# A change to a kernel

A Trainium2 kernel in Tile for eight cores. Each change is traced through the code before it is run; then its result is given, and at the end why.

## The inputs

From the reference program:

~~~python
kernel_name = 'mk_early_fusion_d1_tok_img768_r4_aaea8b'
~~~

The reference program's inputs, by name, type and shape, before any split over the cores:

~~~text
x: bfloat16 [8, 3, 96, 96]
txt: bfloat16 [8, 128, 192]
L0_tok_proj_w: bfloat16 [192, 768]
L0_tok_proj_b: bfloat16 [192]
L0_tok_pos_embed: bfloat16 [1, 36, 192]
L0_attn_e: bfloat16 [2, 512, 192]
L0_attn_p: bfloat16 [2, 512, 192]
L0_attn_ln_w: bfloat16 [192]
L0_attn_W_qk: bfloat16 [12, 192]
L0_attn_W_o: bfloat16 [192, 2304]
L0_attn_wte: bfloat16 [50257, 192]
L0_ffn_ln_w: bfloat16 [192]
L0_ffn_w_router: bfloat16 [192, 16]
L0_ffn_wi: bfloat16 [16, 192, 768]
L0_ffn_wo: bfloat16 [16, 768, 192]
~~~

## The kernel

This version passes the check below.

~~~python
import math
import concourse.bass as bass
from concourse import mybir
C8 = ("core_a", "core_b", "hbm")
BF = mybir.dt.bfloat16
F16 = mybir.dt.float16
F32 = mybir.dt.float32
ALU = mybir.AluOpType
ACTF = mybir.ActivationFunctionType
AX = mybir.AxisListType.X
E = 192
H = 12
NEXP = 16
V = 50257
NW = 9408
G8 = [list(range(8))]
EPS1, EPS2 = 1e-5, 1e-6
def input_shard_spec():
    return {
        "x": (C8, None, None, None),
        "txt": (C8, None, None),
        "L0_attn_W_o": (None, C8),
        "L0_attn_wte": (None, C8),
        "L0_ffn_wi": (C8, None, None),
        "L0_ffn_wo": (C8, None, None),
    }
def kernel(tc, ins, outs):
    nc = tc.nc
    out = outs[0]
    V_, A_, P_, T_, S_ = nc.vector, nc.scalar, nc.gpsimd, nc.tensor, nc.sync
    with tc.sbuf_pool(name="sb", bufs=1) as sb, tc.psum_pool(name="pw_", bufs=3) as pw_, tc.psum_pool(name="ps_", bufs=3) as ps_, tc.psum_pool(name="pa_", bufs=2) as pa_:
        ms = tc.manual_schedule()
        ms.__enter__()
        def st(shape, dt, name):
            return sb.tile(shape, dt, name=name)
        def ps(shape, dt, name, tag="w"):
            return {"w": pw_, "s": ps_, "a": pa_}[tag].tile(shape, dt, name=name, tag=tag)
        wsrc = st([128, 480], BF, "wsrc")
        def warm(n, tag="s"):
            junk = ps([128, 480], F32, "junk", tag)
            for i in range(n):
                T_.matmul(junk[:], ones[:], wsrc[:], start=True, stop=True)
        xs = st([48, 6, 96], BF, "xs")
        H_b = st([128, E], BF, "hb")
        rows = st([13, E], BF, "rows")
        rows_f = st([1, E], BF, "rows_f")
        pw = st([96, 2, 768], BF, "pw")
        wo_n = st([96, 2, 288], BF, "wo_n")
        pos = st([36, E], BF, "pos")
        pb = st([1, E], BF, "pb")
        rt = st([96, 2, NEXP], BF, "rt")
        lnf_row = st([128, E], BF, "lnf_row")
        def xload(q, c):
            q.dma_start(out=xs[16 * c : 16 * c + 16], in_=ins["x"][0, c].rearrange("(h q) w -> q h w", q=16))
        wte = ins["L0_attn_wte"][:].rearrange("r c -> (r c)")
        wt = st([128, NW], BF, "wt")
        wtv = wte[0 : 128 * NW].rearrange("(p f) -> p f", p=128)
        NWC = [0, 2400, 4800, 7200, NW]
        def wload(i):
            return S_.dma_start(out=wt[:, NWC[i] : NWC[i + 1]], in_=wtv[:, NWC[i] : NWC[i + 1]])
        xload(S_, 0)
        xload(A_, 1)
        xload(S_, 2)
        P_.dma_start(out=rows[0:12, :], in_=ins["L0_attn_W_qk"][:, :])
        A_.dma_start(out=pw[:], in_=ins["L0_tok_proj_w"][:].rearrange("(j p) d -> p j d", p=96))
        S_.dma_start(out=H_b[:], in_=ins["txt"][0])
        A_.preload_act_table_set("natural_log_exp_and_others")
        P_.dma_start(out=rows[12:13, :], in_=ins["L0_attn_ln_w"][:].unsqueeze(0))
        S_.dma_start(out=wo_n[:], in_=ins["L0_attn_W_o"][:].rearrange("(j p) d -> p j d", p=96))
        wload(0)
        wload(1)
        ones = st([128, 128], BF, "ones")
        V_.memset(ones[:], 1.0)
        V_.memset(wsrc[:], 0.0)
        warm(7)
        ident = st([128, 128], BF, "ident")
        P_.affine_select(ident[:], ones[:], pattern=[[-1, 128]], compare_op=ALU.is_equal, fill=0.0, base=0, channel_multiplier=1)
        epsc = st([128, 3], F32, "epsc")
        for i, v in enumerate((1e-10 / (1 + EPS1), 1e-5, 1e-11 / (1 + EPS2))):
            V_.memset(epsc[:, i : i + 1], v)
        zeros = st([128, 128], BF, "zeros")
        V_.memset(zeros[:], 0.0)
        mask = st([128, 128], BF, "mask")
        P_.affine_select(mask[:], zeros[:], pattern=[[-1, 128]], compare_op=ALU.is_ge, fill=-1e30, base=0, channel_multiplier=1)
        nreg = st([128, 2], F32, "nreg")
        P_.iota(nreg[:], pattern=[[36, 2]], base=1, channel_multiplier=1, allow_small_or_imprecise_dtypes=True)
        V_.reciprocal(nreg[:], nreg[:])
        P_.dma_start(out=pos[:], in_=ins["L0_tok_pos_embed"][0])
        P_.dma_start(out=pb[:], in_=ins["L0_tok_proj_b"][:].unsqueeze(0))
        P_.dma_start(out=rows_f[:], in_=ins["L0_ffn_ln_w"][:].unsqueeze(0))
        P_.dma_start(out=rt[:], in_=ins["L0_ffn_w_router"][:].rearrange("(k p) e -> p k e", p=96))
        P_.dma_start(out=lnf_row[:], in_=ins["L0_ffn_ln_w"][:].partition_broadcast(128))
        cols = st([96, 2, 13], F32, "cols")
        w2 = st([96, 2, H], F32, "w2")
        lnAs = st([96, 2], F32, "lnAs")
        def small_rows(part):
            if part == 0:
                rps = small_rows.t = ps([96, 2, 14], BF, "rps")
                for k in range(2):
                    T_.transpose(rps[:, k, 0:13], rows[:, k * 96 : k * 96 + 96], ident[0:13, 0:13])
                return
            V_.tensor_copy(cols[:], small_rows.t[:, :, 0:13])
            V_.tensor_mul(w2[:], cols[:, :, 0:H], cols[:, :, 12:13].to_broadcast([96, 2, H]))
            A_.activation(w2[:], w2[:], ACTF.Square, scale=float((1.0 / math.sqrt(E)) ** 0.5 * (1 + EPS1) ** -0.5))
            V_.tensor_scalar(lnAs[:], cols[:, :, 12], float((1 + EPS1) ** -0.5), None, ALU.mult)
        xhT = st([96, 2, 164], BF, "xhT")
        vT = st([96, 2, 164], BF, "vT")
        qw = st([96, 2, H, 164], BF, "qw")
        def stats(src, n, dst, name):
            s6 = st([128, 6], F32, "s6" + name)
            V_.bn_stats(s6[0:n], src)
            V_.bn_aggr(dst, s6[0:n])
        ln = {}
        def ln_stats(c, n, src):
            mv = st([128, 2], F32, f"mv{c}")
            stats(src, n, mv[0:n], f"a{c}")
            rs = st([128, 1], F32, f"rs{c}")
            A_.activation(rs[0:n], mv[0:n, 1:2], ACTF.Ln, bias=epsc[0:n, 0:1])
            A_.activation(rs[0:n], rs[0:n], ACTF.Exp, scale=-0.5)
            ln[c] = (mv, rs)
        def ln_norm(c, n, src):
            mv, rs = ln[c]
            xh = ln[c] = st([128, E], BF, f"xh{c}")
            V_.tensor_scalar(xh[0:n], src, mv[0:n, 0:1], rs[0:n], ALU.subtract, ALU.mult)
        def ln_trans(c, n):
            xh = ln[c]
            xtp = ps([96, 2, 128], BF, "xtp")
            for k in range(2):
                T_.transpose(xtp[:, k, 0:n], xh[0:n, k * 96 : k * 96 + 96], ident[0:n, 0:n])
            ln[c] = xtp
        def ln_evac(c, n):
            lo, hi = (36, 164) if c else (0, 36)
            V_.tensor_copy(xhT[:, :, lo:hi], ln[c][:, :, 0:n])
        def make_vT(c, n):
            xtp = ln[c]
            lo, hi = (36, 164) if c else (0, 36)
            for k in range(2):
                A_.mul(vT[:, k, lo:hi], xtp[:, k, 0:n], lnAs[:, k : k + 1])
        def make_qw(lo, hi, hs, eng=V_):
            nh = hs.stop - hs.start
            eng.tensor_tensor(
                qw[:, :, hs, lo:hi],
                xhT[:, :, lo:hi].unsqueeze(2).to_broadcast([96, 2, nh, hi - lo]),
                w2[:, :, hs].unsqueeze(3).to_broadcast([96, 2, nh, hi - lo]),
                ALU.mult,
            )
        xp = st([48, 576], BF, "xp")
        xpv = xp[:].rearrange("p (w h v) -> p w h v", w=16, h=6)
        V_.tensor_copy(xpv[:], xs[:].rearrange("p h (v w) -> p w h v", w=16))
        small_rows(0)
        xT = st([96, 2, 4, 36], BF, "xT")
        xps = ps([96, 2, 4, 3, 12], F32, "xps")
        for hf in range(2):
            for th in range(3):
                T_.matmul(xps[:, hf, :, th, :].rearrange("p f c -> p c f"), xp[:, th * 192 + hf * 96 : th * 192 + hf * 96 + 96], ident[0:48, 0:48], start=True, stop=True)
        for hf in range(2):
            (V_.tensor_copy if hf else A_.copy)(
                xT[:, hf].rearrange("p d (c r) -> p d c r", r=3),
                xps[:, hf].rearrange("p f t c -> p (f t) c").rearrange("p (r d) c -> p d c r", d=4),
            )
        projT = st([96, 8, E], BF, "projT")
        pjs = []
        def projtrans(g):
            pt = ps([96, 4, E], BF, "pt")
            for c in range(4):
                for j in range(2):
                    T_.transpose(pt[:, c, j * 96 : j * 96 + 96], pw[:, j, (4 * g + c) * 96 : (4 * g + c + 1) * 96], ident[0:96, 0:96])
            pjs.append(pt)
        warm(2)
        projtrans(0)
        ln_stats(1, 128, H_b[:])
        small_rows(1)
        A_.copy(projT[:, 0:4, :], pjs[0][:])
        projtrans(1)
        warm(3)
        ln_norm(1, 128, H_b[:])
        ln_trans(1, 128)
        A_.copy(projT[:, 4:6, :], pjs[1][:, 0:2, :])
        V_.tensor_copy(projT[:, 6:8, :], pjs[1][:, 2:4, :])
        wop = ps([96, 3, E], BF, "wop")
        for m in range(3):
            for j in range(2):
                T_.transpose(wop[:, m, j * 96 : j * 96 + 96], wo_n[:, j, m * 96 : m * 96 + 96], ident[0:96, 0:96])
        hA = ps([36, E], F32, "hA", "a")
        T_.matmul(hA[:], ident[0:36, 0:36], pos[:], start=True, stop=False)
        T_.matmul(hA[:], ones[0:1, 0:36], pb[:], start=False, stop=False)
        for db in range(4):
            for hf in range(2):
                T_.matmul(hA[:], xT[:, hf, db, :], projT[:, db * 2 + hf, :], start=False, stop=(db == 3 and hf == 1))
        wol = st([96, 3 * E], BF, "wol")
        A_.copy(wol[:, 0:384], wop[:].rearrange("p m d -> p (m d)")[:, 0:384])
        ln_evac(1, 128)
        V_.tensor_copy(wol[:, 384:576], wop[:].rearrange("p m d -> p (m d)")[:, 384:576])
        make_qw(36, 164, slice(0, 3))
        ln_stats(0, 36, hA[:])
        make_vT(1, 128)
        A_.copy(wt[0:1, NWC[2] : NWC[2] + 1], wol[0:1, 0:1])
        woT = st([96, 8, 3 * E], BF, "woT")
        with tc.collective(replica_groups=G8, shared_outs=[woT[:]], sems=1) as cc:
            (recv,) = cc.sems
            inc = cc.remote_dma_broadcast_einops(woT[:], wol[:], remote_sem=recv, repeat="R p f -> S p R f")
            cc.wait_inc(recv, inc, acquire=[woT[:]])
        for i in range(2, 4):
            wload(i)
        wt2 = st([81, 24], BF, "wt2")
        S_.dma_start(out=wt2[:], in_=wte[128 * NW : V * 24].rearrange("(p f) -> p f", p=81))
        wi = st([96, 2, 2, 768], BF, "wi")
        S_.dma_start(out=wi[:], in_=ins["L0_ffn_wi"][:].rearrange("e (k p) f -> p e k f", p=96))
        wo = st([128, 2, 6, E], BF, "wo")
        S_.dma_start(out=wo[:], in_=ins["L0_ffn_wo"][:].rearrange("e (p f) d -> p e f d", p=128))
        woh = woT[:].rearrange("p r f -> p (r f)").rearrange("p (h k d) -> p h k d", h=H, k=2)
        make_qw(36, 164, slice(6, 9), P_)
        make_qw(36, 164, slice(9, 12), P_)
        make_qw(36, 164, slice(3, 6))
        ln_norm(0, 36, hA[:])
        Hh = st([128, E], F32, "Hh")
        A_.copy(Hh[0:36, :], hA[:])
        PB = st([128, H, 164], BF, "PB")
        nm = st([128, H], F32, "nm")
        lB = st([128, H], F32, "lB")
        rB = st([128, H], F32, "rB")
        sBs = {}
        def scoresB(g):
            sB = sBs[g] = ps([128, 3, 164], F32, "sB", "s")
            hs = slice(3 * g, 3 * g + 3)
            T_.matmul(sB[:, :, 36:164], ident[:], mask[:].unsqueeze(1).to_broadcast([128, 3, 128]), start=True, stop=False)
            for k in range(2):
                T_.matmul(sB[:, :, 36:164], xhT[:, k, 36:164], qw[:, k, hs, 36:164], start=False, stop=(k == 1))
        def scoresBA(g):
            hs = slice(3 * g, 3 * g + 3)
            for k in range(2):
                T_.matmul(sBs[g][:, :, 0:36], xhT[:, k, 36:164], qw[:, k, hs, 0:36], start=(k == 0), stop=(k == 1))
        def maxB(g):
            hs = slice(3 * g, 3 * g + 3)
            V_.tensor_reduce(nm[:, hs], sBs[g][:], axis=AX, op=ALU.max, negate=True)
        def expB(g):
            for i in range(3):
                h = 3 * g + i
                A_.activation(PB[:, h, :], sBs[g][:, i, :], ACTF.Exp, bias=nm[:, h : h + 1], accum_out=lB[:, h : h + 1])
        def normB(g):
            hs = slice(3 * g, 3 * g + 3)
            V_.reciprocal(rB[:, hs], lB[:, hs])
            for i in range(3):
                h = 3 * g + i
                (P_ if i == 2 else V_).tensor_scalar(PB[:, h, :], PB[:, h, :], rB[:, h : h + 1], None, ALU.mult)
        PA = st([36, H, 36], BF, "PA")
        PAn = st([36, H, 36], BF, "PAn")
        mA = st([36, H], F32, "mA")
        tA = st([36, H, 36], F32, "tA")
        lA = st([36, H], F32, "lA")
        sA_ = []
        def scoresA():
            sA = ps([36, H, 36], F32, "sA")
            sA_.append(sA)
            T_.matmul(sA[:], ident[0:36, 0:36], mask[0:36, 0:36].unsqueeze(1).to_broadcast([36, H, 36]), start=True, stop=False)
            for k in range(2):
                T_.matmul(sA[:], xhT[:, k, 0:36], qw[:, k, :, 0:36], start=False, stop=(k == 1))
        def softA0():
            V_.tensor_reduce(mA[:], sA_[0][:], axis=AX, op=ALU.max)
            V_.tensor_tensor(tA[:], sA_[0][:], mA[:].unsqueeze(2).to_broadcast([36, H, 36]), ALU.subtract)
            A_.activation(PA[:], tA[:], ACTF.Exp)
        def softA1():
            V_.tensor_reduce(lA[:], PA[:], axis=AX, op=ALU.add)
            V_.reciprocal(lA[:], lA[:])
            P_.tensor_tensor(PAn[:], PA[:], lA[:].unsqueeze(2).to_broadcast([36, H, 36]), ALU.mult)
        U = [st([36, H, E], BF, "UA"), st([128, H, E], BF, "UB")]
        ups = {}
        def makeU(c, g):
            n, lo, hi = ((36, 0, 36), (128, 36, 164))[c]
            up = ups[c, g] = ps([128, 2, E], F32, "up")
            for k in range(2):
                T_.matmul(up[0:n], vT[:, k, lo:hi], woh[:, 2 * g : 2 * g + 2, k, :], start=(k == 0), stop=(k == 1))
        def evU(c, g, act):
            n = (36, 128)[c]
            (A_.copy if act else V_.tensor_copy)(U[c][:, 2 * g : 2 * g + 2, :], ups[c, g][0:n])
        wacc = ps([128, 20, 24], F32, "wacc", "a")
        def wte_sum(i0, i1):
            for i in range(i0, i1):
                a, b = i * 480, min(NW, i * 480 + 480)
                T_.matmul(wacc[:].rearrange("p a b -> p (a b)")[:, 0 : b - a], ones[:], wt[:, a:b], start=(i == 0), stop=False)
        PTA = st([36, H, 164], BF, "PTA")
        PTB = st([128, H, 128], BF, "PTB")
        pts = {}
        def transP(g):
            ptb = ps([128, 3, 128], BF, "ptb", "s")
            for i in range(3):
                T_.transpose(ptb[:, i, :], PB[:, 3 * g + i, 36:164], ident[:])
            pta = ps([36, 3, 128], BF, "pta", "s")
            for i in range(3):
                T_.transpose(pta[:, i, :], PB[:, 3 * g + i, 0:36], ident[:])
            pts[g] = (ptb, pta)
        def evP(g, e0, e1):
            hs = slice(3 * g, 3 * g + 3)
            for e, o, i_ in ((e0, PTB[:, hs, :], pts[g][0]), (e1, PTA[:, hs, 36:164], pts[g][1])):
                (A_.copy if e else V_.tensor_copy)(o, i_[:])
        def transA():
            pta = ps([36, H, 36], BF, "ptaa", "s")
            for h in range(H):
                T_.transpose(pta[:, h, :], PAn[:, h, :], ident[0:36, 0:36])
            A_.copy(PTA[:, :, 0:36], pta[:])
        aAB = ps([128, 2, E], F32, "aAB", "a")
        def attend(g):
            for h in range(3 * g, 3 * g + 3):
                T_.matmul(aAB[:, 1, :], PTB[:, h, :], U[1][:, h, :], start=(h == 0), stop=False)
        def attendBA(g):
            for h in range(3 * g, 3 * g + 3):
                T_.matmul(aAB[:, 1, :], PTA[:, h, 36:164], U[0][:, h, :], start=False, stop=False)
        def attendA():
            for h in range(H):
                T_.matmul(aAB[0:36, 0, :], PTA[:, h, 0:36], U[0][:, h, :], start=False, stop=False)
        scoresB(0)
        wte_sum(0, 2)
        scoresB(1)
        wte_sum(2, 4)
        ln_trans(0, 36)
        ln_evac(0, 36)
        make_vT(0, 36)
        make_qw(0, 36, slice(0, 3))
        make_qw(0, 36, slice(3, 6))
        make_qw(0, 36, slice(6, 12))
        scoresB(2)
        scoresBA(0)
        maxB(0)
        expB(0)
        scoresBA(1)
        maxB(1)
        expB(1)
        scoresA()
        scoresBA(2)
        softA0()
        wte_sum(4, 6)
        makeU(1, 0)
        makeU(1, 1)
        evU(1, 0, False)
        maxB(2)
        expB(2)
        normB(0)
        scoresB(3)
        scoresBA(3)
        maxB(3)
        evU(1, 1, True)
        expB(3)
        makeU(1, 2)
        evU(1, 2, False)
        wte_sum(6, 10)
        makeU(1, 3)
        makeU(1, 4)
        softA1()
        normB(1)
        evU(1, 3, False)
        evU(1, 4, True)
        transP(0)
        makeU(1, 5)
        makeU(0, 0)
        normB(2)
        evP(0, 0, 1)
        evU(1, 5, False)
        evU(0, 0, True)
        transP(1)
        makeU(0, 1)
        normB(3)
        evP(1, 0, 1)
        evU(0, 1, False)
        wte_sum(10, 15)
        makeU(0, 2)
        makeU(0, 3)
        evU(0, 2, True)
        evU(0, 3, False)
        transA()
        transP(2)
        evP(2, 0, 1)
        wte_sum(15, 20)
        T_.matmul(wacc[:, 0, :], ones[0:81, :], wt2[:], start=False, stop=True)
        makeU(0, 4)
        makeU(0, 5)
        evU(0, 4, True)
        evU(0, 5, False)
        tri = st([128, 128], BF, "tri")
        P_.affine_select(tri[:], ones[:], pattern=[[1, 128]], compare_op=ALU.is_ge, fill=0.0, base=0, channel_multiplier=-1)
        iota = st([128, 512], F16, "iota")
        P_.iota(iota[:], pattern=[[1, 512]], base=0, channel_multiplier=0, allow_small_or_imprecise_dtypes=True)
        tab = st([1, 8, 2], F16, "tab")
        P_.iota(tab[:], pattern=[[32, 8], [256, 2]], base=-1, channel_multiplier=0, allow_small_or_imprecise_dtypes=True)
        thr = st([128, 2, 2, 8, 2], F32, "thr")
        P_.iota(thr[:], pattern=[[32, 2], [0, 2], [32, 8], [256, 2]], base=32, channel_multiplier=0, allow_small_or_imprecise_dtypes=True)
        thr = thr[:].rearrange("p i c a b -> p i c (a b)")
        onesh = st([1, 128], F16, "onesh")
        P_.memset(onesh[:], 1.0)
        identh = st([128, 128], F16, "identh")
        P_.tensor_copy(identh[:], ident[:])
        jrow = st([1, 64], F16, "jrow")
        P_.iota(jrow[:].rearrange("o (a b c) -> o a b c", a=16, b=2), pattern=[[1, 16], [256, 2], [16, 2]], base=0, channel_multiplier=0, allow_small_or_imprecise_dtypes=True)
        iR = st([64, 8], F32, "iR")
        P_.iota(iR[:], pattern=[[32, 8]], base=0, channel_multiplier=0, allow_small_or_imprecise_dtypes=True)
        sel = st([128, 2, 2, 82], BF, "sel")
        P_.memset(sel[:], 1.0)
        for c, off in ((0, 0), (1, 36)):
            P_.affine_select(sel[:, c], sel[:, c], pattern=[[-1, 2], [-2, 82]], compare_op=ALU.is_equal, fill=0.0, base=off, channel_multiplier=1)
        mv = st([128, 2, 2], F32, "mvb")
        P_.memset(mv[:], 1.0)
        hc = st([128, 2, E], BF, "hc")
        P_.memset(hc[:, 0, :], 0.0)
        jps = ps([64, 1], F32, "jps")
        T_.matmul(jps[:], jrow[:], onesh[0:1, 0:1], start=True, stop=True)
        jv = st([64, 8], F32, "jv")
        V_.tensor_scalar(jv[:], iR[:], jps[:, 0:1], None, ALU.add)
        lfp = ps([96, 2], F32, "lfp")
        for k in range(2):
            T_.matmul(lfp[:, k : k + 1], rows_f[:, k * 96 : k * 96 + 96], ones[0:1, 0:1], start=True, stop=True)
        lnF_ = st([96, 2], F32, "lnF")
        V_.tensor_copy(lnF_[:], lfp[:])
        lnF = [lnF_[:, k : k + 1] for k in range(2)]
        rts = st([96, 2, NEXP], BF, "rts")
        for k in range(2):
            V_.tensor_scalar(rts[:, k, :], rt[:, k, :], lnF[k], None, ALU.mult)
        lnFs = st([96, 2], F32, "lnFs")
        V_.tensor_scalar(lnFs[:], lnF_[:], float((1 + EPS2) ** -0.5), None, ALU.mult)
        P_.tensor_scalar(lnf_row[:], lnf_row[:], float((1 + EPS2) ** -0.5), None, ALU.mult)
        av = st([128, 24], F32, "av")
        V_.tensor_reduce(av[:], wacc[:].rearrange("p a b -> p b a"), axis=AX, op=ALU.add)
        avb = st([128, 24], BF, "avb")
        V_.tensor_scalar(avb[:], av[:], -1.0 / V, None, ALU.mult)
        avg = st([128, 8, 24], BF, "avg")
        with tc.collective(replica_groups=G8, shared_outs=[avg[:]], sems=1) as cc:
            (recv,) = cc.sems
            inc = cc.remote_dma_broadcast_einops(avg[:], avb[:], remote_sem=recv, repeat="R p f -> S p R f")
            cc.wait_inc(recv, inc, acquire=[avg[:]])
        attend(0)
        attend(1)
        transP(3)
        evP(3, 0, 1)
        attend(2)
        attendBA(0)
        attendBA(1)
        attendBA(2)
        attendA()
        attend(3)
        avp = ps([96, 2], F32, "avp")
        for k in range(2):
            T_.matmul(avp[:, k : k + 1], avg[0:1].rearrange("p r f -> p (r f)")[:, k * 96 : k * 96 + 96], ones[0:1, 0:1], start=True, stop=True)
        avc = st([96, 2], BF, "avc")
        V_.tensor_copy(avc[:], avp[:])
        crp = ps([1, 2, E], F32, "crp")
        for g in range(6):
            for k in range(2):
                T_.matmul(crp[:], avc[:, k : k + 1], woh[:, 2 * g : 2 * g + 2, k, :], start=(g == 0 and k == 0), stop=(g == 5 and k == 1))
        cr = st([1, 2, E], BF, "cr")
        V_.tensor_copy(cr[:], crp[:])
        attendBA(3)
        for i in range(2):
            T_.matmul(aAB[0:36, 0, :], ones[0:1, 0:36], cr[:, i, :], start=False, stop=False)
        for i in range(2):
            T_.matmul(aAB[:, 1, :], ones[0:1, :], cr[:, i, :], start=False, stop=(i == 1))
        h2 = st([128, 2, E], F32, "h2")
        warm(6)
        cs = ((1, 128, H_b[:]), (0, 36, Hh[0:36, :]))
        for c, n, src in cs:
            V_.scalar_tensor_tensor(h2[0:n, c, :], aAB[0:n, c, :], nreg[0:n, c : c + 1], src, ALU.mult, ALU.add)
        s6 = st([128, 2, 6], F32, "s6")
        for c, n, _ in cs:
            V_.bn_stats(s6[0:n, c, :], h2[0:n, c, :])
        for c, n, _ in cs:
            V_.bn_aggr(mv[0:n, c, :], s6[0:n, c, :])
        for c, n, _ in cs:
            V_.tensor_scalar(hc[0:n, c, :], h2[0:n, c, :], mv[0:n, c, 0:1], None, ALU.subtract)
        rr = st([128, 2, 2], F32, "rr")
        nzp = ps([96, 2, 256], BF, "nzp")
        nzT = st([96, 2, 256], BF, "nzT")
        for k in range(2):
            for c in (1, 0):
                T_.transpose(nzp[:, k, c * 128 : c * 128 + 128], hc[:, c, k * 96 : k * 96 + 96], ident[:])
            (V_.tensor_copy, A_.copy)[k](nzT[:, k, :], nzp[:, k, :])
        warm(1)
        for i in range(2):
            A_.activation(rr[:, i, :], mv[:, :, 1], ACTF.Ln, bias=epsc[:, i + 1 : i + 2])
        A_.activation(rr[:], rr[:], ACTF.Exp, scale=-0.5)
        lg = ps([128, 2, NEXP], F32, "lg")
        for c in range(2):
            for k in range(2):
                T_.matmul(lg[:, c, :], nzT[:, k, c * 128 : c * 128 + 128], rts[:, k, :], start=(k == 0), stop=(k == 1))
        warm(2)
        mx = st([128, 2], F32, "mx")
        V_.tensor_reduce(mx[:], lg[:], axis=AX, op=ALU.max)
        mxb = mx[:].unsqueeze(2).to_broadcast([128, 2, NEXP])
        oh = st([128, 2, NEXP], BF, "oh")
        V_.tensor_tensor(oh[:], lg[:], mxb, ALU.is_equal)
        ls = st([128, 2, NEXP], F32, "ls")
        V_.tensor_tensor(ls[:], lg[:], mxb, ALU.subtract)
        p = st([128, 2], F32, "p")
        for c in range(2):
            A_.activation(ls[:, c, :], ls[:, c, :], ACTF.Exp, scale=rr[:, 1, c : c + 1], accum_out=p[:, c : c + 1])
        prp = ps([128, 2, NEXP], F32, "prp")
        tabr = tab[:].rearrange("o a b -> o (a b)")
        T_.matmul(prp[:], onesh[:], tabr.unsqueeze(1).to_broadcast([1, 2, NEXP]), start=True, stop=False)
        T_.matmul(prp[:, 0, :], tri[0:36, :], oh[0:36, 0, :], start=False, stop=False)
        T_.matmul(prp[:, 1, :], ones[0:36, :], oh[0:36, 0, :], start=False, stop=False)
        T_.matmul(prp[:, 1, :], tri[:], oh[:, 1, :], start=False, stop=True)
        warm(5)
        g_ = st([128, 2, NEXP], F32, "g_")
        V_.tensor_tensor(g_[:], prp[:], thr[:, 0], ALU.is_ge)
        V_.scalar_tensor_tensor(g_[:], g_[:], 4096.0, prp[:], ALU.mult, ALU.add)
        V_.tensor_tensor(g_[:], g_[:], oh[:], ALU.mult)
        slot = st([128, 2], F32, "slot")
        V_.tensor_reduce(slot[:], g_[:], axis=AX, op=ALU.add)
        V_.reciprocal(p[:], p[:])
        sc = st([128, 2], F32, "sc")
        V_.tensor_mul(sc[:], p[:], rr[:, 1, :])
        FX = 130
        def dispatch(slot, tg, flag=None):
            D = [st([36, 512], BF, "DA" + tg), st([128, 512], BF, "DB" + tg)]
            xd = st([96, 8, FX], BF, "xd" + tg)
            xr = st([96, 8, FX], BF, "xr" + tg)
            for c, n in ((1, 128), (0, 36)):
                V_.tensor_scalar(D[c][:], iota[0:n], slot[0:n, c : c + 1], sc[0:n, c : c + 1], ALU.is_equal, ALU.mult)
            xdps = [ps([96, 2, 8, 32], F32, "xdp" + tg, "s") for k in range(2)]
            for c, n in ((1, 128), (0, 36)):
                for k in range(2):
                    T_.matmul(xdps[k][:], hc[0:n, c, k * 96 : k * 96 + 96], D[c][:], start=(c == 1), stop=(c == 0))
            xdv = xd[:, :, 0:128].rearrange("p r (e k c) -> p k e r c", e=2, k=2)
            V_.tensor_scalar(xdv[:, 0], xdps[0][:], lnFs[:, 0:1], None, ALU.mult)
            A_.mul(xdv[:, 1], xdps[1][:], lnFs[:, 1:2])
            if flag is not None:
                flag(xd)
            with tc.collective(replica_groups=G8, shared_outs=[xr[:]], sems=1) as cc:
                (recv,) = cc.sems
                inc = cc.remote_dma_broadcast_einops(xr[:], xd[:], remote_sem=recv, rearrange="R p S f -> S p R f")
                cc.wait_inc(recv, inc, acquire=[xr[:]])
            return xr
        def combine_mat(slot, tg):
            slh = st([128, 2], F16, "slh" + tg)
            V_.tensor_copy(slh[:], slot[:])
            slp = ps([64, 164], F32, "slp" + tg)
            for c, n, lo, hi in ((0, 36, 0, 36), (1, 128, 36, 164)):
                T_.matmul(slp[:, lo:hi], slh[0:n, c : c + 1].to_broadcast([n, 64]), identh[0:n, 0:n], start=True, stop=True)
            sls = st([64, 164], F16, "sls" + tg)
            V_.tensor_copy(sls[:], slp[:])
            DT = st([64, 8, 164], BF, "DT" + tg)
            for r in range(8):
                V_.tensor_scalar(DT[:, r, :], sls[:], jv[:, r : r + 1], None, ALU.is_equal)
            return DT
        def experts(xr, tg):
            xrv = xr[:, :, 0:128].rearrange("p r (e k c) -> p e k r c", e=2, k=2)
            hT = st([128, 2, 6, 2, 8, 16], BF, "hT" + tg)
            rsend = st([128, 4, E], BF, "rsend" + tg)
            ret = st([64, 8, E], BF, "ret" + tg)
            for e in range(2):
                for g in range(3):
                    hp = ps([128, 2, 8, 32], F32, "hp" + tg, "s")
                    for i in range(2):
                        f = 2 * g + i
                        for k in range(2):
                            T_.matmul(hp[:, i], wi[:, e, k, f:768:6], xrv[:, e, k], start=(k == 0), stop=(k == 1))
                    for i in range(2):
                        f = 2 * g + i
                        o = hT[:, e, f].rearrange("p q b c -> p b q c")
                        i_ = hp[:, i].rearrange("p b (q c) -> p b q c", q=2)
                        if i:
                            V_.tensor_scalar(o, i_, 0.0, None, ALU.max)
                        else:
                            A_.activation(o, i_, ACTF.Relu)
            for e in range(2):
                for q in range(2):
                    yp = ps([128, E], F32, "yp" + tg)
                    for f in range(6):
                        T_.matmul(yp[:], hT[:, e, f, q], wo[:, e, f, :], start=(f == 0), stop=(f == 5))
                    if q:
                        V_.tensor_copy(rsend[:, e * 2 + q, :], yp[:])
                    else:
                        A_.copy(rsend[:, e * 2 + q, :], yp[:])
            with tc.collective(replica_groups=G8, shared_outs=[ret[:]], sems=1) as cc:
                (recv,) = cc.sems
                inc = cc.remote_dma_broadcast_einops(ret[:], rsend[:], remote_sem=recv, rearrange="R (S a) b c -> S (a b) R c")
                cc.wait_inc(recv, inc, acquire=[ret[:]])
            return ret
        fl = st([128, 2], BF, "fl")
        def set_flag(xd):
            V_.tensor_scalar(fl[:], slot[:], 2048.0, None, ALU.is_gt)
            flp = ps([96, 1], F32, "flp")
            T_.matmul(flp[:], ones[0:36, 0:96], fl[0:36, 0:1], start=True, stop=False)
            T_.matmul(flp[:], ones[:, 0:96], fl[:, 1:2], start=False, stop=True)
            V_.tensor_copy(xd[:, :, 128:130], flp[:].unsqueeze(2).to_broadcast([96, 8, 2]))
        xr = dispatch(slot, "0", set_flag)
        prs = st([128, 2, NEXP], F32, "prs")
        A_.copy(prs[:], prp[:])
        DT = combine_mat(slot, "0")
        warm(6)
        s1 = st([128, 2], F32, "s1")
        V_.tensor_scalar(s1[:], rr[:, 0, :], 1.0, None, ALU.add)
        b1 = st([128, 2], F32, "b1")
        V_.scalar_tensor_tensor(b1[:], mv[:, :, 0], -1.0, rr[:, 0, :], ALU.mult, ALU.mult)
        bas = st([128, 2, E], F32, "bas")
        for c, n in ((0, 36), (1, 128)):
            A_.activation(bas[0:n, c, :], h2[0:n, c, :], ACTF.Identity, bias=b1[0:n, c : c + 1], scale=s1[0:n, c : c + 1])
        base = st([128, 2, 2, E], BF, "base")
        def split_base():
            for c, n in ((0, 36), (1, 128)):
                P_.tensor_copy(base[0:n, c, 0, :], bas[0:n, c, :])
                P_.tensor_sub(base[0:n, c, 1, :], bas[0:n, c, :], base[0:n, c, 0, :])
        split_base()
        nov = st([1, 1], F32, "nov")
        V_.tensor_reduce(nov[:], xr[0:1, :, 128], axis=AX, op=ALU.max)
        novi = st([1, 1], mybir.dt.int32, "novi")
        V_.tensor_copy(novi[:], nov[:])
        ret = experts(xr, "0")
        over = nc.values_load(novi[0:1, 0:1], min_val=0, max_val=1 << 20)
        with tc.If(over > 0):
            gt = st([128, 2, NEXP], F32, "gt")
            slot2 = st([128, 2], F32, "slot2")
            V_.tensor_tensor(gt[:], prs[:], thr[:, 0], ALU.is_lt)
            V_.scalar_tensor_tensor(gt[:], gt[:], 4096.0, prs[:], ALU.mult, ALU.add)
            gu = st([128, 2, NEXP], F32, "gu")
            V_.tensor_tensor(gu[:], prs[:], thr[:, 1], ALU.is_ge)
            V_.scalar_tensor_tensor(gt[:], gu[:], 4096.0, gt[:], ALU.mult, ALU.add)
            V_.tensor_scalar(gt[:], gt[:], -32.0, None, ALU.add)
            V_.tensor_tensor(gt[:], gt[:], oh[:], ALU.mult)
            V_.tensor_reduce(slot2[:], gt[:], axis=AX, op=ALU.add)
            pu = st([128, 2], F32, "pu")
            V_.tensor_tensor(gu[:], gu[:], oh[:], ALU.mult)
            V_.tensor_reduce(pu[:], gu[:], axis=AX, op=ALU.add)
            V_.tensor_mul(pu[:], pu[:], sc[:])
            xr2 = dispatch(slot2, "1")
            DT2 = combine_mat(slot2, "1")
            ret2 = experts(xr2, "1")
            for c, n, lo, hi in ((0, 36, 0, 36), (1, 128, 36, 164)):
                u = st([128, E], F32, f"u{c}")
                V_.tensor_mul(u[0:n], hc[0:n, c, :], lnf_row[0:n])
                V_.scalar_tensor_tensor(bas[0:n, c, :], u[0:n], pu[0:n, c : c + 1], bas[0:n, c, :], ALU.mult, ALU.add)
                cp2 = ps([128, E], F32, "cp2")
                for r in range(8):
                    T_.matmul(cp2[0:n], DT2[:, r, lo:hi], ret2[:, r, :], start=(r == 0), stop=(r == 7))
                V_.tensor_tensor(bas[0:n, c, :], bas[0:n, c, :], cp2[0:n], ALU.add)
            split_base()
        cp = ps([82, 2, E], F32, "cp", "a")
        for par in range(2):
            i = 0
            for lh in range(2):
                for c, n in ((0, 36), (1, 128)):
                    T_.matmul(cp[:, par, :], sel[0:n, c, par, :], base[0:n, c, lh, :], start=(i == 0 and par == 0), stop=False)
                    i += 1
        for par in range(2):
            for r in range(8):
                T_.matmul(cp[:, par, :], DT[:, r, par:164:2], ret[:, r, :], start=False, stop=(r == 7 and par == 1))
        fin = st([82, 2, E], BF, "fin")
        A_.copy(fin[:, 0, :], cp[:, 0, :])
        V_.tensor_copy(fin[:, 1, :], cp[:, 1, :])
        gF = st([82, 8, 2 * E], BF, "gF")
        with tc.collective(replica_groups=G8, shared_outs=[gF[:]], sems=1) as cc:
            (recv,) = cc.sems
            inc = cc.remote_dma_broadcast_einops(gF[:], fin[:].rearrange("p c d -> p (c d)"), remote_sem=recv, repeat="R p f -> S p R f")
            cc.wait_inc(recv, inc, acquire=[gF[:]])
        ov = out.rearrange("b (i c) e -> i b (c e)", c=2)
        S_.dma_start(out=ov[:, 0:4], in_=gF[:, 0:4])
        A_.dma_start(out=ov[:, 4:8], in_=gF[:, 4:8])
        ms.__exit__(None, None, None)
~~~

## The check

Each version is built for the chip and then run in the instruction-level simulator with its race detector on. The run must end, and the outputs must be finite and agree with the reference within bounds. A version can fail by a data race, a semaphore race, a deadlock, NaN or inf, wrong values, a read of memory that it has not written, or a refusal by the build. The simulator fills memory that was never written with NaN and refuses most reads of bytes that still belong to an earlier tile. Tile gives a tile its slot at its first write; tiles of one tag take their slots in the order in which the code first writes them, while other ready work may be reordered; a deadlock over slots is found when the kernel is built. The race detector takes semaphore waits and drains, with what follows from them, as order. Queue order serves between TensorE's matmuls and transposes, except in the row-tile case below; on another engine it does not order a compute instruction's write after an earlier compute instruction's read, whatever the distance. It also counts as data races, when nothing orders them, two engines on one PSUM bank and 32-partition quadrant, reads included; two matmuls from different row tiles of one tiling mode into one bank and quadrant; and two Pool instructions in which different Q7 cores both read or both write the same 16 partitions, the cores being counted from each operand's start partition. A wait on an engine's compute instruction covers its earlier compute instructions. Most reads of SBUF or PSUM bytes last written under another tensor's name are refused, padding included.

## Change 1, to the kernel above

~~~diff
--- before.py
+++ after.py
@@ -382,7 +382,7 @@
         tab = st([1, 8, 2], F16, "tab")
         P_.iota(tab[:], pattern=[[32, 8], [256, 2]], base=-1, channel_multiplier=0, allow_small_or_imprecise_dtypes=True)
         thr = st([128, 2, 2, 8, 2], F32, "thr")
-        P_.iota(thr[:], pattern=[[32, 2], [0, 2], [32, 8], [256, 2]], base=32, channel_multiplier=0, allow_small_or_imprecise_dtypes=True)
+        P_.iota(thr[:], pattern=[[56, 2], [0, 2], [32, 8], [256, 2]], base=8, channel_multiplier=0, allow_small_or_imprecise_dtypes=True)
         thr = thr[:].rearrange("p i c a b -> p i c (a b)")
         onesh = st([1, 128], F16, "onesh")
         P_.memset(onesh[:], 1.0)
@@ -611,7 +611,7 @@
             gu = st([128, 2, NEXP], F32, "gu")
             V_.tensor_tensor(gu[:], prs[:], thr[:, 1], ALU.is_ge)
             V_.scalar_tensor_tensor(gt[:], gu[:], 4096.0, gt[:], ALU.mult, ALU.add)
-            V_.tensor_scalar(gt[:], gt[:], -32.0, None, ALU.add)
+            V_.tensor_scalar(gt[:], gt[:], -8.0, None, ALU.add)
             V_.tensor_tensor(gt[:], gt[:], oh[:], ALU.mult)
             V_.tensor_reduce(slot2[:], gt[:], axis=AX, op=ALU.add)
             pu = st([128, 2], F32, "pu")
~~~

### Trace

1. Hunk by hunk.
 - Hunk 1: the iota filling `thr` [128,2,2,8,2] F32 changes from 32+32i+32a+256b to 8+56i+32a+256b. Shape and engine are unchanged.
 - Hunk 2: in `tc.If(over > 0)`, the constant added to `gt` goes from -32.0 to -8.0. No new buffer, pool tag, bank or semaphore appears.

2. First pass. `tab` gives expert (a,b) start-1, with start = 32a+256b. `prp` adds the inclusive count through `tri`, so a token of rank r (from 0) holds start+r. `V_.tensor_tensor(g_[:], prp[:], thr[:, 0], ALU.is_ge)` now marks r>=8 and adds 4096. Rank 0 of expert (0,0) keeps 0; rank 7 keeps 7; rank 8 becomes 4104, matching no `iota` value 0..511. Slots 8..31 of each block stay zero, and relu of zero is zero. The first pass is consistent.

3. Is the branch taken? Each core has 36+128 = 164 tokens over 16 experts, so some expert has at least 11, above 8. `fl` therefore has a one, and `xd[:, :, 128:130]` carries the count to all cores. `nov` is a maximum over all eight senders, so every core enters. A branch that needed 33 tokens of one expert on a core is now taken for any inputs.

4. Second pass, real tokens. Rank 7: 4096+start+7-8, no match. Rank 8: start+0. Rank 39: start+31. Rank 40: start+32, in another block's columns, because `xdp` is [96,2,8,32]; yet `thr[:, 1]` is start+64, so ranks 40..63 are accepted. Does any expert get 41 tokens? The mean load is about 10; the inputs are not printed, so this is possible but not shown. With loads up to 40, `DT` and `DT2` pick complementary tokens, and `bas` receives the rest before `split_base()`. Values close under that condition.

5. Order inside the branch. `experts(xr2, "1")` uses fresh SBUF names and the same PSUM tags; `cp2` and `xdp` get slots under Tile. `base` is rewritten by Pool after its first version, on the same partitions from start 0, so the same Q7 core owns the bytes. The Trainium skill (GPSIMD reference) warns only where a different core wrote them. VectorE reads one PSUM operand in `bas + cp2`. No unordered access is visible, and the tracked accesses carry the waits.

6. Lanes without a token. In half c=0, rows 36..127 hold no image token. `P_.memset(hc[:, 0, :], 0.0)` makes their logits exactly 0, so `oh` is 1 in all 16 columns. `tri[0:36, :]` gives these rows the full image counts. Are later sums still representable?
 - Sum of `prs` over 16 columns: 32·28·2 = 1792, plus 256·8 = 2048, minus 16, plus 36, equals 3860.
 - First pass: at most four experts can hold nine of 36 image tokens, so `slot` <= 3860+4·4096 = 20244. `slh` F16 is finite.
 - Second pass: `V_.tensor_tensor(gt[:], prs[:], thr[:, 0], ALU.is_lt)` sets 1 wherever an expert has at most eight image tokens. With all 16 so, `slot2` = 16·4096+3860-16·8 = 69268.

7. `combine_mat(slot2, "1")` then runs `V_.tensor_copy(slh[:], slot[:])` over all 128 rows and both halves into F16, whose largest finite value is 65504. 69268 becomes inf in rows 36..127 of column 0. One expert with nine image tokens would leave 65172, which is finite; 36 tokens over 16 experts average 2.25, so that is unlikely on all eight cores.

8. Does the inf reach an output? The matmul takes `slh[0:n, c : c + 1]` with n=36 for c=0, so the rows are not used as data; `D` uses `slot[0:n]` likewise. The output stays finite. It remains an inf written on the way, in a live instruction's destination. The Trainium skill does not say how a VectorE fp16 conversion treats overflow.

9. Remaining fields: `pu` in those rows is zero, since no expert reaches 64 image tokens; `sc` is finite because `mv` is set to 1.0; `identh` and `jv` are unchanged. `iota` and `thr` values are exact.

10. Weighing. No race or space fault was found. Overflow to inf in `slh1` is met first and is near certain under ordinary routing, if intermediates are checked. Overlapping slots at rank 40 and above are a later, less likely route to wrong values. The forecast is a non-finite value on the way in the newly entered branch; a pass remains open if only outputs are tested.

Verdict before the run: it produces NaN or inf (chance of passing: 42 in 100).

### Result

The version read memory that it had not written, or went out of bounds.

~~~text
concourse.bass_interp.WorkerFailure: Worker process crashed during simulation: 1 (exit code 1), 3 (exit code 1), 4 (exit code 1), 5 (exit code 1), 6 (exit code 1), 8 (exit code 1)
Worker 1 raised RuntimeError: Attempt to read data for sbuf tensor xd1_848 (id: 115) accessed memory that's partially uninitialized
(The other workers' errors are in this exception's `raised`, and on stderr.)
~~~

## Trying a fix

The message names `xd1_848`: the tile "xd" + tg with tg "1", made by `dispatch(slot2, "1")`. It is [96, 8, 130]. The two evacuations write columns 0:128 only; columns 128:130 are written by `flag(xd)`, and this call leaves flag None. The broadcast then reads all of `xd[:]`. The change's `base=8` sets this off: 164 tokens over 16 experts put at least 11 on one, so `fl` is set and every core enters the branch. One repair supplies those columns; zeroing them keeps the shared send and `FX` unchanged. The same branch entry brings step 7's overflow: `slot2` can reach 69268 in idle rows, above F16's 65504. Capping that conversion at 60000 alters no match, since live slots stay below 512.

~~~diff
--- before.py
+++ after.py
@@ -522,4 +522,6 @@
             if flag is not None:
                 flag(xd)
+            else:
+                V_.memset(xd[:, :, 128:130], 0.0)
             with tc.collective(replica_groups=G8, shared_outs=[xr[:]], sems=1) as cc:
                 (recv,) = cc.sems
@@ -529,5 +531,5 @@
         def combine_mat(slot, tg):
             slh = st([128, 2], F16, "slh" + tg)
-            V_.tensor_copy(slh[:], slot[:])
+            V_.tensor_scalar(slh[:], slot[:], 60000.0, None, ALU.min)
             slp = ps([64, 164], F32, "slp" + tg)
             for c, n, lo, hi in ((0, 36, 0, 36), (1, 128, 36, 164)):
~~~

The send then reads only written bytes, and the capped slots stay finite in F16. No tile or PSUM slot is added. The starting kernel passed, and its branch would have failed on the same unwritten columns, so no expert had over 32 tokens on a core with these inputs; ranks 40 to 63 should not occur. What remains is the branch itself, now run for the first time: its two collectives, semaphores and arithmetic could hide another fault. A pass is the likelier outcome. Chance of passing: 77 in 100.

The patched version passed the check.

The run confirms the two hunks together, not on a chip, so the F16 cap is not shown to be needed. The memset cures the unwritten read and gives up nothing of the change. "live slots stay below 512" is false: real tokens of rank 0 to 7 hold 4088 or more in `slot2`; matching slots stay below 512, and the cap spares both. Ranks 40 to 63 still need mending for other inputs.

## Why change 1 failed

The deciding rule is the check's: it refuses most reads of unwritten memory, this send's among them, and a broadcast of a whole tile reads every column, used or not. Two things protected these lines before the change: `dispatch` "0" passes `set_flag`, which writes the flag columns, and the arm, needing 33 tokens of one expert on one core, was evidently not taken.

On a chip the unwritten bytes would be stale data pushed into `xr2`. `experts` takes only `xr[:, :, 0:128]`, and `nov` reads the first `xr`, so no result depends on them. The code thus points to checker only; not run on a chip.

The trace in hindsight. The forecast was wrong: it named an inf, and the run met an unwritten read. Step 3 came closest, showing that every core enters the branch. Step 5 went through the branch's buffers for order and slots without asking who fills the last two columns of the sent tile.

Step 10 is false where it says "Overflow to inf in `slh1` is met first": the reported failure is another one. The sum 69268 recounts correctly (65536 + 3860 - 128), but the patched version caps the value before the F16 conversion, so its pass does not tell whether the overflow alone would have failed the check.

The rank 40 to 63 overlap from step 4 also remains in the patched version. The starting kernel's pass implies loads of at most 32 on these inputs, so the run does not exercise it.

To carry over. When a change makes a once-skipped `tc.If` arm run, check each buffer read or sent there for a writer of every byte read, especially where a helper's optional argument writes part of it.
